# A change to a kernel

A Trainium2 kernel in raw Bass. Each change is traced through the code before it is run; then its result is given, and at the end why.

## The inputs

From the reference program:

~~~python
kernel_name = 'mk_flamingo_gated_d2_seqx_r4_67ae4e'
~~~

The reference program's inputs, by name, type and shape:

~~~text
x: float32 [16, 128, 256]
ctx_1024: float32 [16, 128, 256]
mask_BxS_ik0: int32 [16, 128]
g_xattn: float32 [2]
g_ffn: float32 [2]
L0_xattn_Wq: float32 [256, 256]
L0_xattn_bq: float32 [256]
L0_xattn_Wk: float32 [256, 256]
L0_xattn_bk: float32 [256]
L0_xattn_Wv: float32 [256, 256]
L0_xattn_bv: float32 [256]
L0_xattn_Wo: float32 [256, 256]
L0_xattn_bo: float32 [256]
L0_ffn_Wg: float32 [16, 256]
L0_ffn_W1: float32 [16, 256, 256]
L0_ffn_W2: float32 [16, 128, 256]
L0_ffn_Ws1: float32 [256, 512]
L0_ffn_Ws2: float32 [256, 256]
L1_xattn_Wq: float32 [256, 256]
L1_xattn_bq: float32 [256]
L1_xattn_Wk: float32 [256, 256]
L1_xattn_bk: float32 [256]
L1_xattn_Wv: float32 [256, 256]
L1_xattn_bv: float32 [256]
L1_xattn_Wo: float32 [256, 256]
L1_xattn_bo: float32 [256]
L1_ffn_router_w: float32 [256, 8]
L1_ffn_router_b: float32 [8]
L1_ffn_W1: float32 [8, 256, 1024]
L1_ffn_b1: float32 [8, 1024]
L1_ffn_W2: float32 [8, 1024, 256]
L1_ffn_b2: float32 [8, 256]
~~~

## The kernel

This version passes the check below. Parts that the changes do not touch are left out, as marked.

~~~python
from contextlib import ExitStack
import concourse.bass as bass
from concourse import mybir
F32 = mybir.dt.float32
BF16 = mybir.dt.bfloat16
I32 = mybir.dt.int32
U16 = mybir.dt.uint16
ALU = mybir.AluOpType
ACT = mybir.ActivationFunctionType
AX = mybir.AxisListType
P = 128
T = 16
# ... lines 13 to 26 left out
SLOT_TILES = (48, 40)
# ... lines 28 to 32 left out
SPARE = tuple(n - 2 * T for n in SLOT_TILES)
# ... lines 34 to 36 left out
class Tile:
    def __init__(self, r, off, unroll=2):
        self.r, self.off, self.unroll = r, off, unroll
    def plus(self, k):
        return Tile(self.r, self.off + k, self.unroll)
    @property
    def v(self):
        return self.unroll * self.r + self.off
    @property
    def par(self):
        return self.off % 2
    @property
    def half(self):
        return self.unroll // 2 * self.r + self.off // 2
    @property
    def quarter(self):
        assert self.unroll == 4
        return self.r + self.off // 4
def column_of(ap, n):
    return ap[:, n.v % T:n.v % T + 1]
def at(ap, i):
    return ap[:, bass.ds(i, 1), :].rearrange("p a d -> p (a d)")
def need(eng, sem, v):
    if isinstance(v, int) and v <= 0:
        return
    eng.wait_ge(sem, v)
def known(eng, t, offsets):
    if not isinstance(t.v, int):
        for k in offsets:
            eng.lower_val(t.v + k)
def column(ap, first, r, last, width):
    return ap[:, first:first + last + width][:, bass.ds(r, width)]
class Experts:
# ... lines 70 to 76 left out
    def fetch(self, table, j):
        self.eng.reg_load(self.loaded, table[0:1, bass.ds(j.v, 4)])
# ... lines 79 to 82 left out
    def last(self, scale, back=1):
        return self.bounded(self.eng.snap(self.kept[back - 1]), scale)
class Gate:
    def __init__(self, eng, passed):
        self.eng, self.passed, self.count, self.trips = eng, passed, 0, 1
    def __call__(self, *waits):
        for sem, v in waits:
            need(self.eng, sem, v)
        if not all(isinstance(v, int) for _, v in waits):
            self.eng.sem_inc(self.passed, 1)
            self.count += self.trips
    def close(self):
        if self.count:
            self.eng.wait_ge(self.passed, self.count)
def slab_half(L, half):
# ... lines 98 to 104 stand in the diff
    if step < 6:
        return [(step, half, T + step) for half in range(2)]
    return [ALONE[step]] if step in ALONE else []
def shared_bank(t):
    return (0, 1, 4, 6)[t.v % 4]
def inside(t, k):
    return not isinstance(t.v, int) or 0 <= t.v + k < T
def step_is(t, *steps):
    return isinstance(t.v, int) and t.v in steps
ROWS_LAST = {16: (9, 10), 17: (11, 12), 18: (13, 14, 15)}
# ... lines 115 to 132 left out
def pair_of(q):
    return [Tile(0, q), Tile(0, q + 1)]
LEFT = [[Tile(0, q), Tile(0, q + 1)] for q in range(8, T, 2)]
def tiles(eng, n, first, last, step, gate=None, unroll=2):
    trips = (n - first - last) // unroll
    assert first + unroll * trips + last == n
# ... lines 139 to 148 left out
    for i in range(n - last, n):
        step(Tile(0, i, unroll))
def build(nc, A, out):
    with ExitStack() as ctx:
# ... lines 153 to 158 left out
        bank = [ctx.enter_context(nc.psum_tensor(f"bank{i}", [P, 512], F32)) for i in range(8)]
# ... lines 160 to 183 left out
        zeros = blank[:, 0:2 * D]
# ... lines 185 to 188 left out
        slot_now = sb("slot_now", [P, 2, 2], I32)
        tile_row = sb("tile_row", [P, 48], I32)
        tile_expert = sb("tile_expert", [P, 48], I32)
        tile_code = sb("tile_code", [P, SLOT_TILES[1]])
# ... lines 193 to 199 left out
        identb, onesb, earlier = (cb[:, i * P:(i + 1) * P] for i in range(3))
# ... lines 201 to 233 left out
        gathered = [ygot, [part(D) for _ in range(2)]]
# ... lines 235 to 261 left out
        whom, weight, same, inverse = (x[:, 2, c:c + n] for c, n in ((0, SLOT_TILES[1]), (64, SLOT_TILES[1]), (128, 2), (132, 4)))
# ... lines 263 to 282 left out
        qmask = arena[:, o:o + 2 * T * P].bitcast(I32)
# ... lines 284 to 286 left out
        def chosen(L):
# ... lines 288 to 292 left out
            pair, rest, tmp = (some(2 * E).rearrange("p (t e) -> p t e", t=2) for _ in range(3))
# ... lines 294 to 297 left out
            return pair, rest, tmp, (oh0, oh1), prod, both, m, m3, r
        xg = [nc.dram_tensor(f"xg{L}", [EXPERTS[L] * REGION + SPARE[L] * P, w], dt, kind="Internal").ap()
              for L, (w, dt) in enumerate(((2 * D, BF16), (D + TAG, I32)))]
        y = nc.dram_tensor("y0", [SLOT_TILES[0] * P, D], F32, kind="Internal").ap()
        const_in = sem("const_in")
        cf_in, cb_in, stairs_in, gate_in, mask_in = sem("cf_in"), sem("cb_in"), sem("stairs_in"), sem("gate_in"), sem("mask_in")
# ... lines 304 to 323 left out
        dve_link = sem("dve_link")
        picked, both_ok, pe_rank, rank_read, pair_ok = (
            sem(s) for s in ("picked", "both_ok", "pe_rank", "rank_read", "pair_ok"))
# ... lines 327 to 330 left out
        sh_up, sh_sig, sh_h, sh_hi, sh_lo, sh_dn, sh_x = (
# ... lines 332 to 336 left out
        got = sem2("got")
# ... lines 338 to 346 left out
        def fill_tails(eng, L, first, n, done):
            regs = [eng.alloc_register(f"tail{L}_{first}_{i}") for i in range(4)]
            for e in range(first, first + n, 4):
                eng.reg_load(regs, tail[0:1, e:e + 4])
                for r in regs:
                    after = nc.s_assert_within(eng.snap(r), 0, EXPERTS[L] * REGION - P,
                                               skip_runtime_bounds_check_because="a region has P rows more than tokens")
                    eng.dma_start(xg[L][bass.ds(after, P), :], blank[:].bitcast(I32) if L else zeros).then_inc(done, 16)
        block = ctx.enter_context(nc.Block())
        @block.sync
        def _(sp):
            small = [(wr[:].rearrange("p k e -> p (k e)"), A["wr"]), (b1[:], A["b1"]),
                     (rb[:], A["L1_ffn_router_b"].partition_broadcast(P))]
            assert len(small) == SMALL
            def load_x(t):
                sp.dma_start(at(x, t.v), A["x"][bass.ds(t.v, 1)].rearrange("a p d -> (a p) d")).then_inc(x_in[t.par], 16)
            def load_ctx(L, t):
                n = t.plus(T * L)
                need(sp, pe_v, n.v - 1)
                sp.dma_start(ctxT[t.par], A["ctxT"][bass.ds(t.v, 1)].rearrange("a p d -> (a p) d")).then_inc(ctx_in[t.par], 16)
            def load_stage(L, step):
                for tile, half, n in staged(L, step):
# ... lines 369 to 372 left out
                    sp.dma_start(stage[:, c], A[f"slab{L}"][tile][:, c]).then_inc(stage_in[half], 16)
            def load_ahead_stage(step):
                tile, half, k = AHEAD[step]
                need(sp, ahead_lo, k)
                sp.dma_start(stage[:, slab_half(1, 1)], A["slab1"][tile][:, slab_half(1, half)]).then_inc(ahead_in, 16)
            def load_wat(L, n):
                i = "qkvo".index(n)
                sp.dma_start(wat[:, i].rearrange("p k d -> p (k d)"), A[f"wat{L}"][i]).then_inc(wat_in[n], 16)
            def store(t):
                need(sp, x_ok, t.v + T + 1)
                sp.dma_start(out[bass.ds(t.v * P, P), :], at(x, t.v)).then_inc(stored[t.par], 16)
            def load_bias(L):
                need(sp, bias_ok, 2 * L)
                sp.dma_start(bias32, A[f"bias{L}"].partition_broadcast(P)).then_inc(bv_in, 16)
            load_x(Tile(0, 0))
            sp.dma_start(gates[:], A["gates"].partition_broadcast(P)).then_inc(gate_in, 16)
            sp.dma_start(cf[:], A["cf"]).then_inc(cf_in, 16)
            load_bias(0)
            load_wat(0, "k")
            load_ctx(0, Tile(0, 0))
            sp.dma_start(cb[:].bitcast(U16), A["cb"]).then_inc(cb_in, 16)
            sp.dma_start(stairs.bitcast(U16), A["stairs"]).then_inc(stairs_in, 16)
# ... lines 395 to 397 left out
            load_ctx(0, Tile(0, 1))
# ... lines 399 to 402 left out
            for L in range(2):
                if L:
                    for o in range(2):
                        sp.wait_ge(ex[0][f"out{o}"], 16 * SLOT_TILES[0] // 4)
                    sp.wait_ge(got[0], 32)
                    load_stage(1, 0)
                def attend(t, L=L):
                    if not isinstance(t.v, int) or t.v + 2 < T:
                        load_ctx(L, t.plus(2))
# ... lines 412 to 418 left out
                    if L == 0 and t.v == 3:
                        sp.dma_start(sstage, A["shared_w"]).then_inc(sw_in, 16)
                    some = SPARE[L] * P // T
                    if isinstance(t.v, int) and t.v == 0:
                        sp.wait_ge(zero_set, 1)
                    if L and isinstance(t.v, int) and t.v == 0:
                        sp.wait_ge(blank_ok, 1)
                    sp.dma_start(xg[L][bass.ds(some * t.v + EXPERTS[L] * REGION, some), :],
                                 blank[some * t.par:some * t.par + some, :].bitcast(I32) if L else zeros[0:some, :]).then_inc(zero_out, 16)
# ... lines 428 to 449 left out
                def row_of(J, i, L=L):
                    r = sp.value_load(tile_row[0:1, bass.ds(2 * J.v + i, 1)])
                    return nc.s_assert_within(r, 0, EXPERTS[L] * REGION + (SPARE[L] - 1) * P,
                                              skip_runtime_bounds_check_because="the table is clamped when it is made")
                def load_rows(J, L=L, s=s, row_of=row_of):
                    if L and not isinstance(J.v, int):
                        sp.lower_val(J.v - 1)
                        sp.lower_val(2 * J.v - 2)
                    if L:
                        need(sp, tags_read, J.v - 1)
                    need(sp, s["pe_rT"], 2 * J.v - 2)
                    for i in range(2):
                        sp.dma_start((rows_in if L else rows0)[J.par][:, i, :], xg[L][bass.ds(row_of(J, i), P), :]).then_inc(s[f"rows{J.par}"], 16)
                def load_ahead(J, L=L, load_rows=load_rows):
                    if not isinstance(J.v, int) or J.v + 2 < SLOT_TILES[L] // 2:
                        load_rows(J.plus(2))
                load_rows(Tile(0, 0))
                load_rows(Tile(0, 1))
                if L == 0:
                    load_ctx(1, Tile(0, 0))
                    load_ctx(1, Tile(0, 1))
                    sp.wait_ge(sh_up, T)
                    load_bias(1)
                    sp.dma_start(qmask, A["qmask"].partition_broadcast(P)).then_inc(mask_in, 16)
                if L:
                    sp.wait_ge(code_ok, 1)
                    sp.dma_start(b2, A["L1_ffn_b2"].rearrange("e d -> (e d)").partition_broadcast(P).rearrange("p (e d) -> p e d", e=8)).then_inc(b2_in, 16)
                tiles(sp, SLOT_TILES[L] // 2, 2, 2, load_ahead)
            for s in stored:
                sp.wait_ge(s, 16 * T // 2)
            for i, o in enumerate(added):
                sp.wait_ge(o, 16 * len(range(i, RUN_TILES[1], 4)))
        @block.gpsimd
        def _(pool):
            gate = Gate(pool, gate_sem["pool"])
            pool.memset(zeros[:], 0.0).then_inc(zero_set, 1)
# ... lines 486 to 489 left out
            def power(w, n):
                need(pool, ve_ok[w], n.v + 1)
                to = column_of(kept_rstd, n) if w else rstd[w][:]
                pool.tensor_tensor(to, vareps[w][:], mhalf[:], ALU.pow).then_inc(rstd_ok[w], 1)
            def split_lo(L, step):
                for tile, half, n in staged(L, step):
                    c = slab_half(L, half)
                    pool.wait_ge(hi_ok[half], n + 1)
                    if L and tile == 7:
                        pool.wait_ge(q_ok, T + T // 2 * (half + 1))
                    pool.tensor_tensor(wlo[L][:, tile, c], stage[:, c], whi[L][:, tile, c], ALU.subtract).then_inc(lo_ok[half], 1)
            def split_ahead(step):
                tile, half, k = AHEAD[step]
                c = slab_half(1, half)
                pool.wait_ge(ahead_hi, k + 1)
                pool.tensor_tensor(wlo[1][:, tile, c], stage[:, slab_half(1, 1)], whi[1][:, tile, c], ALU.subtract).then_inc(ahead_lo, 1)
            def split_shared(half):
                c = slice(half * NS // 2, (half + 1) * NS // 2)
# ... lines 508 to 521 stand in the diff
                pool.tensor_tensor(xs[row_buffer(L, t)][:, D:2 * D], xr, xs[row_buffer(L, t)][:, 0:D], ALU.subtract).then_inc(xs_ok, 1)
            def low_turned(t):
                need(pool, xnT_ok[1], t.v + 1)
                gate((xthi_ok, t.v + 1))
                pool.tensor_tensor(at(xT, t.v)[:, KT * P:], xnT[2 + t.par], at(xT, t.v)[:, 0:KT * P], ALU.subtract).then_inc(xt_ok, 1)
            def shared_low(t):
                pool.wait_ge(sh_hi, t.v + 1)
                pool.tensor_tensor(sh_hlo[t.par], sh_hid[t.par], sh_hhi[t.par], ALU.subtract).then_inc(sh_lo, 1)
            def scatter(L, t):
                n = t.plus(T * L)
# ... lines 532 to 534 left out
                for c in range(2):
                    pool.indirect_dma_start(xg[L], bass.IndirectOffsetOnAxis(ap=slot_pair[:, c, t.v % 4:t.v % 4 + 1], axis=0),
                                            xs_tagged[row_buffer(L, t)].bitcast(I32) if L else xs[t.par][:, 0:2 * D], None).then_inc(scattered[row_buffer(L, t)], 16)
            def store_y(J):
                s = ex[0]
                n = min(2, RUN_TILES[0] - 2 * J.v) if isinstance(J.v, int) else 2
                need(pool, s["y"], 2 * J.v + n)
                dst = y.rearrange("(j i p) d -> j p i d", i=2, p=P)[bass.ds(J.v, 1)].rearrange("a p i d -> (a p) i d")
                pool.dma_start(dst, yrow[J.par]).then_inc(s[f"out{J.par}"], 16)
            def add_rows(j):
# ... lines 545 to 547 left out
                pool.indirect_dma_start(out, bass.IndirectOffsetOnAxis(ap=whom[:, j:j + 1], axis=0), yrow[j % 4 // 2][:, j % 2, :], None,
                                        compute_op=ALU.add).then_inc(added[j % 4], 16)
            for L in range(2):
                if L:
                    pool.wait_ge(cf_in, 16)
                    pool.tensor_copy(blank[:, 2 * D:2 * D + 2].bitcast(F32), ids[:, T:T + 1]).then_inc(blank_ok, 1)
                    for o in range(2):
                        pool.wait_ge(ex[0][f"out{o}"], 16 * SLOT_TILES[0] // 4)
                    pool.wait_ge(index_ok, 1)
                    fetch(Tile(0, 0))
                    fetch(Tile(0, 1))
                power(0, Tile(0, T * L))
                if L:
                    fetch(Tile(0, 2))
                power(0, Tile(0, T * L + 1))
                def attend(t, L=L):
                    made, sent = rows_at(L, t), rows_sent(L, t)
                    jobs = staged(L, t.v - 1) if 1 <= t.v < T else []
                    if inside(t, -1) and t.v < T:
                        if jobs or L == 0:
                            pool.wait_ge(pe_s, 4 * (T * L + t.v) + 1)
                        split_lo(L, t.v - 1)
                        if L == 0 and t.v - 1 in AHEAD:
                            split_ahead(t.v - 1)
# ... lines 572 to 583 stand in the diff
                        power(1, t.plus(T * L - 2))
                    if L and t.v == T:
                        scatter(L, Tile(0, 10))
                    if t.v == T:
                        power(1, t.plus(T * L - 1))
# ... lines 589 to 601 stand in the diff
                    if t.v == T - 1:
                        power(1, t.plus(T * L - 1))
                        if L:
                            pool.wait_ge(pe_pv, T * L + T)
                            scatter(L, Tile(0, 9))
                        else:
                            split_lo(L, t.v)
                    if L == 0 and t.v == T:
                        scatter(L, sent[0])
                        low_rows(L, made[0])
# ... lines 612 to 615 left out
                    if L == 0 and t.v >= T:
                        for i, k in enumerate(made):
# ... lines 618 to 620 left out
                            if t.v == T + 2:
                                for q in ([], LEFT[0], LEFT[1] + LEFT[2] + LEFT[3])[i]:
                                    shared_low(q)
                tiles(pool, T + LAG, T + LAG, 0, attend, gate)
                if L == 0:
                    tiles(pool, SLOT_TILES[0] // 2, 2, 2, store_y)
# ... lines 627 to 632 left out
        def _(act):
# ... lines 634 to 665 left out
            def high_rows(L, t):
# ... lines 667 to 670 left out
                act.activation(xr, at(x, t.v), ACT.Identity, scale=kept_rstd[:, bass.ds(t.v, 1)],
                               bias=kept_shift[:, bass.ds(t.v, 1)]).then_inc(xr_ok, 1)
# ... lines 673 to 682 left out
            def inverse_sums(L, t):
                n = t.plus(T * L)
                need(act, pe_pv, n.v + 1)
                need(act, o_ok, n.v)
                act.activation(rsum, bank[4][:, D:2 * D], ACT.Ln).then_inc(ln_ok, 1)
                need(act, ln_ok, n.v + 1)
                act.activation(rsum, rsum, ACT.Exp, scale=-1.0).then_inc(rs_ok, 1)
# ... lines 690 to 696 left out
            def shared_gate(t):
                need(act, sh_up, t.v + 1)
# ... lines 699 to 708 left out
            def shared(pair):
                for q in pair:
                    shared_gate(q)
                for q in pair:
                    shared_high(q)
# ... lines 714 to 727 left out
            for L in range(2):
# ... lines 729 to 742 left out
                def attend(t, L=L):
# ... lines 744 to 754 left out
                    if L == 0 and t.v == T:
                        shared(pair_of(0))
# ... lines 757 to 778 left out
                    if L == 0 and t.v >= T:
                        shared(pair_of(2 * (t.v - T) + 2))
                        for k in rows[1:2]:
                            high_rows(L, k)
                    if inside(t, -1) and t.v < T:
                        inverse_sums(L, t.plus(-1))
                    if L == 0 and inside(t, 1):
                        queries(t.plus(1))
                    if inside(t, 0):
                        max_copy(L, t)
                        for k in rows:
                            high_rows(L, k)
                            if L:
                                row_tags_in(k)
# ... lines 793 to 800 stand in the diff
                        fade(10)
                        high_rows(L, Tile(0, 10))
                        row_tags_in(Tile(0, 10))
                    if L == 0 and isinstance(t.v, int) and t.v == 5:
                        act.wait_ge(sw_in, 16)
                        act.activation(shi, sstage, ACT.Copy).then_inc(sws_ok, 1)
                tiles(act, T + LAG, T + LAG, 0, attend, gate)
                if L:
                    act.wait_ge(tail_ok, 2)
                    fill_tails(act, 1, EXPERTS[1] // 2, EXPERTS[1] // 2, tail_out[1])
                    act.wait_ge(lo_ok[1], T + 10)
                if L == 0:
                    for i, pair in enumerate(LEFT):
                        shared(pair)
# ... lines 815 to 826 left out
                def expert0(j, s=s):
# ... lines 828 to 833 left out
                    if not isinstance(j.v, int) or j.v + 2 < RUN_TILES[0]:
# ... lines 835 to 839 left out
                def expert1(j, s=s, experts=experts, number=number):
                    if not isinstance(j.v, int) or j.v + 2 < RUN_TILES[1]:
                        turn(j.plus(2))
                    if j.off % 4 == 0:
                        known(act, j, range(-3, 7))
                        experts.fetch(tile_expert, j)
# ... lines 846 to 862 left out
        def _(dve):
# ... lines 864 to 887 left out
            def scores(L, t):
# ... lines 889 to 894 left out
                to = mrow.rearrange("p (i c) -> p i c", i=4)
                need(dve, mx_ok, 4 * n.v + 4)
                need(dve, pe_mt, n.v)
                dve.tensor_scalar(to[:, :, 0:GH], rowmax, -1.0, None, ALU.mult).then_inc(mh_ok, 1)
                need(dve, mh_ok, n.v + 1)
                dve.scalar_tensor_tensor(out=to[:, :, GH:2 * GH], in0=rowmax, scalar=-1.0, in1=to[:, :, 0:GH], op0=ALU.mult,
# ... lines 901 to 936 left out
            def combine(t):
                need(dve, got[t.par], 32 * (t.half + 1))
                for c, done in enumerate((half_ok, cx_ok)):
                    dve.scalar_tensor_tensor(out=at(x, t.v), in0=gathered[t.par][c], scalar=gsel[:, c, bass.ds(t.v, 1)],
# ... lines 941 to 943 left out
            def rows_low(t):
                dve.wait_ge(xshi_ok, T + t.v + 1)
                to = xs[row_buffer(1, t)]
                dve.tensor_tensor(to[:, D:2 * D], xr, to[:, 0:D], ALU.subtract).then_inc(xs_ok, 1)
            def logits(L, t):
                n, E = t.plus(T * L), EXPERTS[L]
                pair = chosen(L)[0][:, t.par, :]
# ... lines 951 to 954 left out
                else:
                    dve.tensor_tensor(pair, bank[7][:, D:D + E], rb[:], ALU.add).then_inc(lg_ok, 1)
            def choose(L, t, part):
                n, E = t.plus(T * L), EXPERTS[L]
                pair, rest, tmp, ohs, prod, both, m, m3, r = chosen(L)
                oh, at4, rank = ohs[t.v // 2 % 2], t.v % 4, tmp
                if part < 2:
                    if part == 0:
                        need(dve, lg_ok, n.v + 2)
                    values = pair[:, part, :] if L else at(logit.rearrange("p (t e) -> p t e", t=T), t.v + part)
# ... lines 965 to 1004 left out
            def shared(pair):
                for q in pair:
                    shared_h(q)
                for q in pair:
                    if q.v >= 2:
                        shared_x(q.plus(-2))
                for q in pair:
                    if q.v < LEFT[0][0].v:
                        shared_low(q)
            for L in range(2):
# ... lines 1015 to 1033 left out
                else:
# ... lines 1035 to 1037 left out
                    for o in range(2):
                        dve.wait_ge(ex[0][f"out{o}"], 16 * SLOT_TILES[0] // 4)
# ... lines 1040 to 1048 left out
                    dve.wait_ge(mask_in, 16)
                    dve.tensor_scalar(qrow.rearrange("p t q -> p (t q)"), qmask, 0.0, 0.25, ALU.not_equal, ALU.mult).then_inc(qrow_ok, 1)
# ... lines 1051 to 1054 left out
                if L:
                    dve.wait_ge(qrow_ok, 1)
                    queries(t0)
                def attend(t, L=L, loaded=loaded):
                    def last(k, *parts):
                        for part in parts:
                            choose(L, Tile(0, k), part)
                    if inside(t, 0):
                        scores(L, t)
                    if L and inside(t, 1):
                        queries(t.plus(1))
                    if inside(t, -1) and t.v < T:
                        divide(L, t.plus(-1))
                    if L and inside(t, 2):
                        combine(t.plus(2))
                    if inside(t, 2):
                        moments(0, L, t.plus(2), loaded(t.plus(2)))
                    if inside(t, -2) and t.v < T:
                        moments(1, L, t.plus(-2), (x_ok, t.v + T * L - 1))
                    if inside(t, 2):
                        normalise(0, L, t.plus(2))
                    if L and inside(t, -1) and t.v < T - 1:
                        residual(L, t.plus(-1))
                    if inside(t, -2) and t.v < T:
                        normalise(1, L, t.plus(-2))
                    if L and t.v == T:
                        rows_low(Tile(0, 11))
# ... lines 1082 to 1085 left out
                    if L == 0 and t.v == T:
                        shared(pair_of(0))
                    if t.v < T:
                        if t.v % 2 and t.v >= 5:
                            last(t.v - 5, *range(1 + L))
                        if L == 0 and t.v % 2 == 0 and t.v >= 6:
                            last(t.v - 6, 1)
                    if L and t.v == T:
                        logits(L, t.plus(-3))
                    if step_is(t, T - 1, T):
                        normalise(1, L, t.plus(-1))
                    if t.v == T - 1:
                        divide(L, t)
                        if L:
                            rows_low(Tile(0, 10))
                    if t.v < T + 1 - L and inside(t, -3):
                        logits(L, t.plus(-3))
                    if t.v < T and t.v % 2 == 1 - L and t.v >= 7 - L:
                        last(t.v - 7 + L, 2, 3)
                    if t.v == T - 1:
                        if L:
                            last(10, 2, 3)
                        else:
                            last(10, 1)
                    elif t.v == T:
                        if L == 0:
                            last(10, 2, 3)
                        last(12, 0, 1)
                        if L:
                            rows_low(Tile(0, 12))
                        logits(L, t.plus(-2))
                        if L == 0:
                            shared(pair_of(2))
                    elif t.v == T + 1:
                        last(12, 2, 3)
                        if L:
                            rows_low(Tile(0, 13))
                        else:
                            shared(pair_of(4))
                        logits(L, t.plus(-2))
                        last(14, 0, 1)
                    elif t.v == T + 2:
# ... lines 1128 to 1140 stand in the diff
                link(dve.tensor_scalar(whole, count, float(P - 1), None, ALU.add))
                link(dve.tensor_scalar(whole, whole, 7, 7, ALU.logical_shift_right, ALU.logical_shift_left))
                ends = [small[10][:, 0:E], small[11][:, 0:E]]
                link(dve.tensor_copy(ends[0], whole))
                link(dve.tensor_scalar(count, ends[0], -1.0, float(REGION), ALU.mult, ALU.add))
                step, a = 1, 0
                while step < E:
                    dve.tensor_copy(ends[1 - a][:, 0:step], ends[a][:, 0:step])
                    link(dve.tensor_tensor(ends[1 - a][:, step:E], ends[a][:, step:E], ends[a][:, 0:E - step], ALU.add))
                    step, a = 2 * step, 1 - a
                if L == 0:
                    shared(LEFT[0])
# ... lines 1153 to 1156 left out
                if L == 0:
                    shared(LEFT[1])
# ... lines 1159 to 1196 left out
                if L == 0:
                    weights_begin()
                    for pair in LEFT[2:]:
                        shared(pair)
                    for q in LEFT[-1]:
# ... lines 1202 to 1207 left out
                def result(j, L=L, s=s, number=number):
                    need(dve, s["dn"], j.v + 1)
                    J = j.off % 4 // 2
                    if L == 0:
                        need(dve, s[f"out{J}"], 16 * j.quarter)
                    to = yrow[J][:, j.par, :]
                    if L and isinstance(j.v, int) and j.v == 0:
                        dve.wait_ge(b2_in, 16)
                    if L == 0:
                        dve.tensor_copy(to, bank[6 + j.par][:, 0:D]).then_inc(s["y"], 1)
                    else:
# ... lines 1219 to 1222 left out
                        dve.tensor_scalar(to, yraw[j.par], weight[:, bass.ds(j.v, 1)], tgate[:, 3:4], ALU.mult, ALU.mult).then_inc(scaled, 1)
                def weigh(j, s=s):
                    which, code, fade = (row_tags[j.off // 2 % 2][:, :, k] for k in range(3))
                    c, J = bass.ds(j.v, 2), j.off // 2 % 2
                    inv = inverse[:, 2 * J:2 * J + 2]
# ... lines 1228 to 1238 left out
                def expert0(j, s=s, result=result):
# ... lines 1240 to 1245 left out
                    if not isinstance(j.v, int) or j.v > 1:
# ... lines 1247 to 1250 left out
                def expert1(j, s=s, result=result, experts=experts, number=number):
                    more = not isinstance(j.v, int)
                    if j.off == 4 and more or j.off == SLOT_TILES[1] - 4:
                        for i in (1, 2):
                            number[j.off - i] = (None, experts.last(D, i))
                    if j.off % 4 == 0:
                        experts.fetch(tile_expert, j)
# ... lines 1258 to 1286 left out
        def _(pe):
# ... lines 1288 to 1293 left out
            def proj_k(L, t):
# ... lines 1295 to 1297 left out
                for m in range(KT):
                    to = bank[6][:, m * P:(m + 1) * P]
                    for k in range(KT):
                        pe.matmul(to, wat[:, 1, k, m * P:(m + 1) * P], ctxT[t.par][:, k * P:(k + 1) * P], start=(k == 0), stop=False)
                    i = pe.matmul(to, bias3[:, D + m * P:D + (m + 1) * P], terms, start=False, stop=True)
                i.then_inc(pe_k, 1)
            def proj_v(L, t):
# ... lines 1305 to 1309 left out
                to = bank[6][:, D:2 * D]
                for k in range(KT):
                    pe.matmul(to, ctxT[t.par][:, k * P:(k + 1) * P], wat[:, 2, k, :], start=(k == 0), stop=False)
                pe.matmul(to, terms, bias3[:, 2 * D:3 * D], start=False, stop=True).then_inc(pe_v, 1)
            def proj_q(L, t):
# ... lines 1315 to 1319 left out
                for m in range(KT):
                    to = bank[6][:, m * P:(m + 1) * P]
                    for k in range(KT):
                        pe.matmul(to, wat[:, 0, k, m * P:(m + 1) * P], xnT[t.par][:, k * P:(k + 1) * P], start=(k == 0), stop=False)
                    i = pe.matmul(to, bias3[:, m * P:(m + 1) * P], terms, start=False, stop=True)
# ... lines 1325 to 1327 left out
            def hide(turned, last):
                for b in range(4):
                    for i in range(4):
                        first = turned * STAIR + 96 - 32 * b
                        mm = pe.matmul(bank[i][:].rearrange("p (c t) -> p c t", c=GH)[:, :, strip(b)], stairs[strip(i), first:first + P],
                                       identb[strip(i), strip(i)].unsqueeze(1).to_broadcast([32, GH, 32]), start=False,
                                       stop=(last and b == 3), skip_group_check=True)
                        if last and b == 3:
# ... lines 1336 to 1405 left out
                pe.matmul(ranks, earlier, both, start=True, stop=False, skip_group_check=True)
                pe.matmul(ranks[:, E:2 * E], onesb, both[:, 0:E], start=False, stop=True, skip_group_check=True)
                pe.matmul(totals, onesb, both[:, 0:E], start=True, stop=False, skip_group_check=True)
                i = pe.matmul(totals, onesb, both[:, E:2 * E], start=False, stop=True, skip_group_check=True)
                i.then_inc(pe_rank, 1)
            def route(L, t):
                n, E, e0 = t.plus(T * L), EXPERTS[L], 16 * L
                need(pe, xnT_ok[1], n.v + 1)
                for k in range(KT):
                    i = pe.matmul(bank[7][:, D:D + E], xnT[2 + t.par][:, k * P:(k + 1) * P], wr[:, k, e0:e0 + E],
                                  start=(k == 0), stop=(k == KT - 1))
                i.then_inc(pe_lg, 1)
            def idle(n):
                with pe.Fori(0, n):
                    for _ in range(2):
                        pe.matmul(bank[7][:], zeros[:, 0:P], zeros, start=True, stop=True)
            w1h, w1l = (w[:, 0:KT * 2 * FS].rearrange("p (k f) -> p k f", k=KT) for w in (shi, slo))
            w2h, w2l = (w[:, KT * 2 * FS:].rearrange("p (k f) -> p k f", k=KT) for w in (shi, slo))
            def shared_down(t):
                need(pe, sh_lo, t.v + 1)
                need(pe, sh_x, t.v - 1)
                for k in range(KT):
                    f = slice(k * P, (k + 1) * P)
                    for q, (a, b) in enumerate(((sh_hhi, w2h), (sh_hlo, w2h), (sh_hhi, w2l))):
                        i = pe.matmul(bank[2 + t.par][:, 0:D], a[t.par][:, f], b[:, k, :],
                                      start=(k == 0 and q == 0), stop=(k == KT - 1 and q == 2))
                i.then_inc(sh_dn, 1)
            def shared_up(t):
                if t.v == 0:
                    pe.wait_ge(sws_ok, 3)
                    pe.wait_ge(exp_ok, 4 * T)
                need(pe, xt_ok, t.v + 1)
                need(pe, sh_h, t.v - 3)
                xt = at(xT, t.v)
                for m in range(4):
                    for k in range(KT):
                        hi, lo = xt[:, k * P:(k + 1) * P], xt[:, (KT + k) * P:(KT + k + 1) * P]
                        f = slice(m * P, (m + 1) * P)
                        for q, (w, v) in enumerate(((w1h, hi), (w1h, lo), (w1l, hi))):
# ... lines 1445 to 1454 stand in the diff
                if L == 0:
                    idle(4)
                    pe.wait_ge(cf_in, 16)
                    turn_x(0, L, t0)
                    pe.wait_ge(cb_in, 16)
                    idle(4)
                else:
                    idle(6)
                pe.wait_ge(wat_in["k"], 16 * (L + 1))
                pe.wait_ge(bias_ok, 2 * L + 1)
                proj_k(L, t0)
                if L:
# ... lines 1467 to 1471 left out
                    idle(6)
                    turn_x(0, L, t0)
                    idle(1)
# ... lines 1475 to 1487 left out
                def attend(t, L=L, late=late):
# ... lines 1489 to 1493 left out
                    if inside(t, -1) and v < T:
                        weigh_v(L, t.plus(-1))
                    if inside(t, 1):
                        proj_q(L, t.plus(1))
                    if inside(t, 0):
                        turn_max(L, t)
                        score_turned(L, t)
                        less_max(L, t)
                    if inside(t, 1):
# ... lines 1503 to 1509 stand in the diff
                    if inside(t, 2):
                        proj_k(L, t.plus(2))
                        need(pe, mt_ok, t.plus(T * L).v + 1)
                        turn_x(0, L, t.plus(2))
                    if inside(t, -2) and v >= T - 1:
                        need(pe, mt_ok, min(v + 1, T) + T * L)
                        if v >= T:
                            need(pe, xnT_ok[1], v - 2 + T * L)
                        turn_x(1, L, t.plus(-2))
# ... lines 1519 to 1521 left out
                        need(pe, x_ok, v + T * L)
                    if v % 2 == 1 - L and 7 - L <= v < T:
                        rank(L, t.plus(-7 + L))
                    if v == T - L:
                        rank(L, Tile(0, 10))
                    if v <= T and inside(t, -3):
                        route(L, t.plus(-3))
                    if inside(t, -2) and v < T - 1:
                        need(pe, mt_ok, t.plus(T * L).v + 1)
# ... lines 1531 to 1568 stand in the diff
                    need(pe, s["rT"], j.v - 1)
                    to = bank[j.par][:, 0:2 * P].bitcast(BF16)
                    for c in range(4):
                        i = pe.transpose(to[:, c * P:(c + 1) * P], rows[J][:, j.par, c * P:(c + 1) * P], identb)
                    i.then_inc(s["pe_rT"], 1)
                slabs = SLAB[L] * (1 + 3 * L)
                most = (EXPERTS[L] - 1) * slabs
                apart = SLAB[1] if L else T * SLAB[0]
                w_hi, w_lo = arena[:, 0:65536 - SLAB[1]], arena[:, apart:65536]
                def up(e, j, L, m, k, to):
                    c = m * P + k * (2 * SLAB[1] if L else 2 * F0)
                    hi, lo = (rowsT[j.off % 4][:, i * P:(i + 1) * P] for i in (k, KT + k))
                    for q, (w, v) in enumerate(((w_hi, hi), (w_hi, lo), (w_lo, hi))):
                        i = pe.matmul(to, column(w, c, e, most, P), v, start=(k == 0 and q == 0),
# ... lines 1583 to 1607 left out
                def begin(j, L=L, s=s, turn_rows=turn_rows, experts=experts, number=number, slabs=slabs):
                    more = not isinstance(j.v, int)
                    if j.off == 4 and more or j.off == SLOT_TILES[L] - 4:
                        for i in (1, 2):
                            number[j.off - i] = experts.last(slabs, i)
                    if j.off % 4 == 0:
                        if not more and j.v == 0:
                            experts.fetch(tile_expert, j)
# ... lines 1616 to 1627 left out
                def end(j, L=L, experts=experts, number=number):
                    if j.off % 4 == 1 and (not isinstance(j.v, int) or j.v + 4 < SLOT_TILES[L]):
                        experts.fetch(tile_expert, j.plus(3))
                    if j.off == 3 or j.off == 7 and not isinstance(j.v, int):
                        for i in (1, 2):
                            experts.keep(number[j.off + 1 - i], i)
                def expert0(j, s=s, begin=begin, end=end, up=up, down=down, hidden_ready=hidden_ready, number=number):
                    before = not isinstance(j.v, int) or j.v > 1
# ... lines 1636 to 1648 left out
                def expert1(j, s=s, begin=begin, end=end, up=up, down=down, hidden_ready=hidden_ready, number=number):
                    before = not isinstance(j.v, int) or j.v > 1
# ... lines 1651 to 1681 left out
def laid_out(inputs):
# ... lines 1683 to 1689 left out
    for L in range(2):
# ... lines 1691 to 1694 left out
    for L in range(2):
# ... lines 1696 to 1700 left out
    f["qmask"] = c(v["mask_BxS_ik0"].reshape(-1))
# ... lines 1702 to 1731 left out
~~~

## The check

Each version is built for the chip and then run in the instruction-level simulator with its race detector on. The run must end, and the outputs must be finite and agree with the reference within bounds. A version can fail by a data race, a semaphore race, a deadlock, NaN or inf, wrong values, a read of memory that it has not written, or a refusal by the build. The simulator fills memory that was never written with NaN and refuses most reads of bytes that still belong to an earlier tile.

## Change 1, to the kernel above

~~~diff
--- before.py
+++ after.py
@@ -98,7 +98,7 @@
     return slice(half * SLAB[L] // 2, (half + 1) * SLAB[L] // 2)
 AHEAD = {step: (10 + k // 2, k % 2, k) for k, step in enumerate((0, 1, 2, 3, 4, 8, 9, 10, 11, 12, 13, 14))}
 ALONE = {6: (6, 0, T + 6), 7: (6, 1, T + 6), 8: (8, 0, T + 7), 9: (8, 1, T + 7), 10: (9, 0, T + 8), 11: (9, 1, T + 8),
-         12: (7, 0, T + 9), 15: (7, 1, T + 9)}
+         12: (7, 0, T + 9), 14: (7, 1, T + 9)}
 def staged(L, step):
     if L == 0:
         return [(step, half, step) for half in range(2)]
@@ -508,14 +508,18 @@
                 pool.wait_ge(sws_ok, 1)
                 pool.tensor_tensor(slo[:, c], sstage[:, c], shi[:, c], ALU.subtract).then_inc(sws_ok, 1)
             def fetch(t):
+                fetch_first(t)
+                fetch_half(t, 1)
+            def fetch_first(t):
                 gate((got[t.par], 32 * t.half), (cx_ok, t.v - 1))
                 if t.v == 1:
                     pool.wait_ge(pe_s, 4 * T)
                 pool.tensor_copy(slot_now[:, t.par].unsqueeze(2), slot[:, :, bass.ds(t.v, 1)]).then_inc(now_ok, 1)
                 gate((now_ok, t.v + 1))
-                for c in range(2):
-                    pool.indirect_dma_start(gathered[t.par][c], None, y,
-                                            bass.IndirectOffsetOnAxis(ap=slot_now[:, t.par, c:c + 1], axis=0)).then_inc(got[t.par], 16)
+                fetch_half(t, 0)
+            def fetch_half(t, c):
+                pool.indirect_dma_start(gathered[t.par][c], None, y,
+                                        bass.IndirectOffsetOnAxis(ap=slot_now[:, t.par, c:c + 1], axis=0)).then_inc(got[t.par], 16)
             def low_rows(L, t):
                 n = t.plus(T * L)
                 gate((xshi_ok, n.v + 1))
@@ -572,12 +576,11 @@
                         if L == 0 and t.v in (6, 7):
                             split_shared(t.v - 6)
                         pool.wait_ge(pe_pv, T * L + t.v)
-                    early = L and inside(t, 3) and not sent and len(jobs) != 1
                     if L and t.v < T:
                         for k in sent:
                             scatter(L, k)
-                    if early:
-                        fetch(t.plus(3))
+                    if L and inside(t, 3):
+                        fetch_first(t.plus(3))
                     if inside(t, 2):
                         power(0, t.plus(T * L + 2))
                     if inside(t, -2) and t.v < T:
@@ -589,13 +592,11 @@
                     if L and t.v >= T:
                         for k in {T: (11,), T + 1: (12, 13), T + 2: (14, 15)}[t.v]:
                             scatter(L, Tile(0, k))
-                        if t.v == T + 2:
-                            split_lo(L, T - 1)
                     if L == 0 and t.v < T:
                         for k in sent:
                             scatter(L, k)
-                    if L and inside(t, 3) and not early:
-                        fetch(t.plus(3))
+                    if L and inside(t, 3):
+                        fetch_half(t.plus(3), 1)
                     if t.v < T:
                         for k in made:
                             low_rows(L, k)
@@ -793,8 +794,10 @@
                         exps(L, t)
                         for i, job in enumerate(staged(L, t.v)):
                             split_hi(L, *job)
-                            if t.v == T - 1 and i == 0:
+                            if L == 0 and t.v == T - 1 and i == 0:
                                 inverse_sums(L, t)
+                        if L and t.v == T - 1:
+                            inverse_sums(L, t)
                         if L == 0 and t.v in AHEAD:
                             split_ahead(t.v)
                     if L and t.v == T - 1:
@@ -1128,13 +1131,13 @@
                         last(14, 2, 3)
                         if L == 0:
                             shared(pair_of(6))
-                        else:
-                            rows_low(Tile(0, 14))
-                            rows_low(Tile(0, 15))
                 tiles(dve, T + LAG, T + LAG, 0, attend, gate)
                 E, nj = EXPERTS[L], SLOT_TILES[L]
                 dve.wait_ge(rank_read, T // 2 * (L + 1))
                 dve.tensor_copy(tail[:, 0:E], taken[:, 0:E]).then_inc(tail_ok, 1)
+                if L:
+                    rows_low(Tile(0, 14))
+                    rows_low(Tile(0, 15))
                 small = [rsmall[:, i * T:(i + 1) * T] for i in range(16)]
                 count, whole = small[8][:, 0:E], small[9].bitcast(I32)[:, 0:E]
                 link(dve.tensor_tensor(count, taken[:, 0:E], region[:, 0:E], ALU.subtract))
@@ -1445,10 +1448,6 @@
                             i = pe.matmul(bank[shared_bank(t)][:, m * P:(m + 1) * P], w[:, k, f], v,
                                           start=(k == 0 and q == 0), stop=(k == KT - 1 and q == 2))
                 i.then_inc(sh_up, 1)
-            def shared(t):
-                shared_up(t)
-                if t.v >= 2:
-                    shared_down(t.plus(-2))
             pe.wait_ge(zero_set, 1)
             for L in range(2):
                 t0, t1 = Tile(0, 0), Tile(0, 1)
@@ -1503,7 +1502,7 @@
                         proj_v(L, t.plus(1))
                     if L == 0 and v == T:
                         for q in pair_of(0):
-                            shared(q)
+                            shared_up(q)
                     if inside(t, -1):
                         bank7_read(L, v - 1, max(0, v - 3), 6 if L and v == T else max(0, (v - 6 + L) // 2))
                         proj_o(L, t.plus(-1))
@@ -1531,38 +1530,48 @@
                         turn_x(1, L, t.plus(-2))
                     if v == T:
                         if L == 0:
-                            for q in pair_of(2):
-                                shared(q)
+                            shared_up(Tile(0, 2))
+                            shared_up(Tile(0, 3))
+                            shared_down(Tile(0, 0))
+                            shared_down(Tile(0, 1))
                         bank7_read(L, T, 14, 6)
                         route(L, t.plus(-2))
                     elif v == T + 1:
                         if L == 0:
-                            shared(Tile(0, 4))
+                            shared_up(Tile(0, 4))
+                            shared_up(Tile(0, 5))
+                            shared_down(Tile(0, 2))
                         bank7_read(L, T, 15, 6)
                         rank(L, Tile(0, 12))
                         if L == 0:
-                            shared(Tile(0, 5))
+                            shared_down(Tile(0, 3))
                         bank7_read(L, T, 15, 7)
                         route(L, t.plus(-2))
                     elif v == T + 2:
                         if L == 0:
-                            shared(Tile(0, 6))
+                            shared_up(Tile(0, 6))
+                            shared_up(Tile(0, 7))
+                            shared_down(Tile(0, 4))
                         bank7_read(L, T, 16, 7)
                         rank(L, Tile(0, 14))
                         if L == 0:
-                            shared(Tile(0, 7))
+                            shared_down(Tile(0, 5))
                 tiles(pe, T + LAG, T + LAG, 0, attend)
                 if L == 0:
-                    for pair in LEFT:
-                        for q in pair:
-                            shared(q)
+                    for a, b in LEFT:
+                        shared_up(a)
+                        shared_up(b)
+                        shared_down(a.plus(-2))
+                        shared_down(b.plus(-2))
                     for q in LEFT[-1]:
                         shared_down(q)
                     pe.wait_ge(sh_x, T)
                 s = ex[L]
+                if L:
+                    idle(8)
                 pe.wait_ge(slot_ok, L + 1)
                 if L:
-                    idle(14)
+                    idle(5)
                 def turn_rows(j, s=s, rows=rows1 if L else rows0):
                     J = j.off % 4 // 2
                     need(pe, s[f"rows{J}"], 32 * (j.quarter + 1))
~~~

### Trace

1. The hunks in order.
 - `ALONE`: job (7, 1, T+9) moves from step 15 to step 14 (stage half 1, `whi`/`wlo` tile 7, `hi_ok[1]`, `lo_ok[1]`).
 - Pool `fetch` splits into `fetch_first` and `fetch_half` (`slot_now`, `gathered`, `now_ok`, `got`).
 - Pool `attend`: `early` goes. `fetch_first` follows the scatters, and `fetch_half(.., 1)` comes after the powers. `split_lo(L, T - 1)` at T+2 goes.
 - ACT: for L=1, `inverse_sums` at T-1 moves out of the staged loop.
 - DVE: `rows_low` of 14 and 15 moves past the `tail` copy (`xs`, `xs_ok`).
 - PE: `shared` is replaced by explicit ups then downs (banks 0, 1, 4, 6 and 2, 3; `sh_up`, `sh_dn`).
 - PE: `idle(14)` after the `slot_ok` wait becomes `idle(8)` before it and `idle(5)` after (bank 7).

2. The staged job. Does stage half 1 keep its order? Its jobs are numbered T+6 (step 7), T+7 (9), T+8 (11), T+9 (now 14), so numbers still rise with steps. Pool at t=15 has `jobs = staged(1, 14)`, waits `hi_ok[1]` at 26, and increments `lo_ok[1]` to 26. ACT's later `act.wait_ge(lo_ok[1], T + 10)` is also 26. The removed call at T+2 would have found `staged(1, 15)` empty. For tile 7, half 1, pool waits `q_ok` at 16+8·2=32. Query 15 is made in DVE's `attend(14)`, after PE's `proj_q(15)` in its own `attend(14)`, so neither needs pool's step 15. The SP wait lines for the stage are left out; the printed counts close.

3. `inverse_sums`. At L=1, t=15 the staged list is now empty, so the call inside the loop would vanish; the added `if L and t.v == T - 1: inverse_sums(L, t)` supplies it once. At L=0 the list has two entries, and i==0 gives one call. The `ln_ok` and `rs_ok` counts stay.

4. The split fetch. For t=0, `fetch_first(3)` waits `got[1]` at 32·1 and `cx_ok` at 2. Tile 1's gathers are then whole, and combine(1), the last reader of `gathered[1]`, is done. `slot_now[:, 1]` is rewritten and waited on through `now_ok` at 4. The c=1 gather follows on the same queue. DVE's combine(3) waits `got[1]` at 64, so both must land; each adds 16 with at most one tile outstanding on that semaphore. Can the calls between stall? `power(0, 18)` needs moments(0) of tile 2, which needs combine(2), whose two gathers were issued before the loop. At t=12, `fetch_first(15)` waits `cx_ok` at 14, combine(13), from DVE's `attend(11)`. No circle.

5. `rows_low(14)`, `rows_low(15)`. DVE reaches them after `rank_read` 16 and the tail copy. Is there a circle with ACT? ACT may hold `high_rows(15)` until row 14's low part, but the ranks come from PE's `rank(14)` and DVE's own `choose`. ACT's `fill_tails` wait on `tail_ok` 2 is met before `rows_low`. Pool's scatters of 14 and 15 only come later. Nothing in the printed lines loops back.

6. PE shared order, L=0. At T: up 0, 1, then up 2, 3, down 0, 1. `shared_up(3)` writes bank 6 and needs `sh_h` at 0 or less; `shared_down(0)` needs `sh_lo` 1, which DVE gives in `shared(pair_of(0))`. At T+1: up 4 needs `sh_h` 1, up 5 needs 2; both were done by pair 0. Down 2 needs `sh_lo` 3 and `sh_x` 1, both from DVE's pair 2 at T, before DVE blocks in `last(12, 2, 3)` on `rank(12)`. Then `rank(12)`, down 3. At T+2: up 6 and 7 need `sh_h` 3 and 4, from pair 2; down 4 needs `sh_lo` 5 and `sh_x` 3, from pair 4. For the leftovers, up 8 and 9 need 5 and 6, down 6 and 7 follow, and at the end down 12, 13, then 14, 15. Each tile has one up and one down, in rising order, and the up banks repeat after four tiles under the `sh_h` wait. No stall.

7. The moved idling. `idle(n)` loops `pe.matmul(bank[7][:], zeros[:, 0:P], zeros, start=True, stop=True)`: it writes the whole of bank 7, all 128 partitions. What is PE's last use of that bank in L=1? At v=18 the lines run `bank7_read(L, T, 16, 7)`, then `rank(L, Tile(0, 14))`. The definition of `ranks` is left out. However, the last argument of `bank7_read` follows the ranks read (6 before `rank(12)`, 7 before `rank(14)`, `(v - 6 + L) // 2` before `proj_o`). A guard on bank 7 that counts ranks places `ranks` and `totals` in bank 7, next to the logits at `bank[7][:, D:D + E]`.

8. Does any wait stand between `rank(14)` and `idle(8)`? For L=1 the path is `tiles(pe, ...)` ending (no gate is passed), the `if L == 0` block skipped, `s = ex[L]`, then `idle(8)`. The wait at v=18 asked for 7 ranks read, and rank 14 is the eighth. The loop inside `idle` has no semaphore. `pe.wait_ge(slot_ok, L + 1)` now comes after those 16 matmuls.

9. The reader: DVE in `last(14, 2, 3)` waits for `pe_rank`, raised by the last matmul of `rank(14)`, and then reads the ranks. PE issues the idle matmuls right behind `rank(14)`, and nothing makes them wait for that read. On the Trainium skill's PSUM page, two engines in one bank and quadrant at once collide, and a matmul with `first_mm` overwrites its outputs. Here `start=True` writes zeros over the ranks. Formerly all of this idling stood after `slot_ok`, which follows DVE's use of the ranks. The same read and write are now unordered.

10. Weighing. Steps 2 to 6 leave no fault in the printed lines. Step 9 leaves an unordered PE write against a DVE read of bank 7, present on every schedule because no semaphore joins them. Wrong ranks would be a consequence, and the race detector should report the race first. One unseen support is the definition of `ranks`, for which the `bank7_read` counts are strong evidence. The forecast is a data race on bank 7 at the end of the second layer's attention.

Verdict before the run: it fails with a data race (chance of passing: 12 in 100).

### Result

The version failed with a data race.

~~~text
PsumBankConflict: PSUM bank conflict (core 0): DVE READ(bank7) and the earlier PE WRITE(bank7) both use PSUM bank 7, partitions 0-31, and nothing orders them: the earlier instruction is PE instruction #5097 and engine DVE is only synchronized with PE instructions through #5095.
Prior Instruction I-13422 :  PE Matmult out=[dt.float32@bank7_set:[[512, 128], [1, 512]]] in=[dt.bfloat16@blank_set:[[520, 128], [1, 512]], dt.bfloat16@blank_set:[[520, 128], [1, 128]]] start_tensor_calc=True stop_tensor_calc=True tile_size=(128, 128) tile_position=(0, 0) 
Current Instruction I-6428 : DVE TensorTensor wait:S[pe_rank]>=16 out=[dt.float32@choice_set+32:[[314, 128], [1, 16]]] in=[dt.float32@bank7_set+288:[[512, 128], [1, 16]], dt.float32@taken_set:[[16, 128], [0, 2], [1, 8]]] op=AluOpType.add  update:S[dve_link]++1
~~~

## Trying a fix

Steps 7 to 9 found this. PE #5097 is a full-width `idle(8)` matmul in bank 7; the DVE read at column 288 waited `pe_rank` for 16, the eighth rank of layer 1. The repair tried here makes PE wait for eight rank reads before `idle(8)`; `idle(5)` stays behind `slot_ok`.

~~~diff
--- before.py
+++ after.py
@@ -1569,4 +1569,5 @@
                 s = ex[L]
                 if L:
+                    bank7_read(L, T, 16, 8)
                     idle(8)
                 pe.wait_ge(slot_ok, L + 1)
~~~

The guard already used before each `rank` call now asks for rank read 8, so the idle matmuls follow DVE's last read; the 16 logits were awaited at T + 2. From PE, DVE needs only `rank(14)`, already issued, to supply that count, so no circle arises. The guard's body is left out, so its coverage of both rank reads is likely, not seen. A second fault in the reordered fetch or shared work could still have been hidden. Chance of passing: 85 in 100.

The patched version passed the check.

The pass confirms that one more `bank7_read`, asking for eight rank reads, orders the idle matmuls of `idle(8)` behind DVE's use of bank 7; the patched version was not run on a chip. It cures the fault, and gives up the overlap of that idling with DVE's last rank reads. What the guard waits on was guessed from its arguments, as its body is left out; the pass supports the guess.

## Why change 1 failed

The message and the Trainium skill's PSUM page give the rule: two engines in one bank and quadrant at once collide. Before the change, all of this idling stood behind `pe.wait_ge(slot_ok, L + 1)`, which protected DVE's read. On a chip an overlap would give `PSUM_COLLISION` and wrong reads, and a start matmul landing earlier would overwrite the ranks with zeros (not run).

The trace in hindsight. The forecast was right. Steps 8 and 9 decided it: no wait stands between `rank(14)` and `idle(8)`, and the reader waits only for `pe_rank`. Step 7 inferred from the `bank7_read` counts that the ranks lie in bank 7, since the definition of `ranks` is left out; the message's read of `bank7_set` settles that doubt. The counts recomputed hold: `pe_rank` 16 is eight ranks in each of two layers, `idle(8)` is 16 matmuls, job (7, 1, T+9) gives `hi_ok[1]` 26, and `q_ok` is 32. Step 5's absence of a circle rested partly on left-out ACT lines. The patched version ran to its end with the moved `rows_low` calls in place, so no deadlock showed there.

To carry over. When filler matmuls are moved ahead of a semaphore wait, check which PSUM bank they write and whether another engine's last access to that bank, a read or a write, was ordered only by the wait they now precede.
